# Adapter weight fold moved to three-pass split operands, and the last batch's feed-forward, add and store split into column halves

A Trainium2 kernel in raw Bass, reviewed for correctness before it was run.

## The reference

~~~python
import numpy as np
import jax
import jax.numpy as jnp
def _softmax(x, axis=-1):
    return jax.nn.softmax(x, axis=axis)
def _gelu(x):
    return jax.nn.gelu(x, approximate=True)
def _silu(x):
    return jax.nn.silu(x)
def _sigmoid(x):
    return jax.nn.sigmoid(x)
def _layernorm(x, axis=-1, eps=1e-05):
    m = jnp.mean(x, axis=axis, keepdims=True)
    v = jnp.var(x, axis=axis, keepdims=True)
    return (x - m) / jnp.sqrt(v + eps)
def _scatter_add(tgt, idx, src, axis=0):
    return tgt.at[idx].add(src)
def _segment_sum(src, seg, n):
    return jax.ops.segment_sum(src, seg, n)
kernel_name = 'mk_flamingo_gated_d2_seqx_r8_3d45a7'
def setup_inputs(seed: int=0):
    np.random.seed(seed)
    _w = jnp.asarray
    def _rec_inputs():
        import jax
        import jax.numpy as jnp
        _rk = jax.random.key(seed)
        x = -0.000125 + 0.9999 * jax.random.normal(jax.random.fold_in(_rk, 1), (8, 128, 512), jnp.float32)
        _lenS = 128 - jax.random.randint(jax.random.fold_in(_rk, 7), (8,), 0, max(1, 128 // 4) + 1, jnp.int32)
        _lenS2 = 128 - jax.random.randint(jax.random.fold_in(_rk, 8), (8,), 0, max(1, 128 // 4) + 1, jnp.int32)
        _ctx_4096P = jax.random.normal(jax.random.fold_in(_rk, 11), (8, 16, 512), jnp.float32)
        _ctx_4096c = jax.random.dirichlet(jax.random.fold_in(_rk, 511), 0.3 * jnp.ones((16,), jnp.float32), (8, 128))
        _ctx_4096t = jnp.einsum('bsk,bkd->bsd', _ctx_4096c, _ctx_4096P)
        _ctx_4096t = _ctx_4096t * jax.lax.rsqrt(jnp.mean(jnp.square(_ctx_4096t)) + 1e-12) * 0.953939
        ctx_4096 = -1.52775e-05 + 0.999936 * (_ctx_4096t + 0.3 * jax.random.normal(jax.random.fold_in(_rk, 611), (8, 128, 512), jnp.float32))
        _validS = jnp.arange(128)[None, :] < _lenS[:, None]
        _validS2 = jnp.arange(128)[None, :] < _lenS2[:, None]
        _causal = jnp.tril(jnp.ones((128, 128), dtype=bool))
        mask_1x1xSxS2_ff0 = jnp.where(jnp.ones((1, 1, 128, 128), dtype=bool), 0.0, -1000000000.0).astype(jnp.float32)
        _g = jax.random.normal(jax.random.fold_in(_rk, 9001), (2, 2), jnp.float32)
        _g = jnp.sign(_g) * jnp.maximum(jnp.abs(_g), 1.0) + (_g == 0) * 1.0
        g_xattn = _g[0]
        g_ffn = _g[1]
        return (x, ctx_4096, mask_1x1xSxS2_ff0, g_xattn, g_ffn)
    x, ctx_4096, mask_1x1xSxS2_ff0, g_xattn, g_ffn = _rec_inputs()
    def _L0_xattn_setup():
        import jax, jax.numpy as jnp
        import numpy as np
        H = 8
        C = 2
        def _autocorrelation(Q, K, V):
            B, L, D = Q.shape
            d = D // H
            q = Q.reshape(B, L, H, d).transpose(0, 2, 1, 3)
            k = K.reshape(B, L, H, d).transpose(0, 2, 1, 3)
            v = V.reshape(B, L, H, d).transpose(0, 2, 1, 3)
            qf = jnp.fft.fft(q, axis=2)
            kf = jnp.fft.fft(k, axis=2)
            corr = jnp.fft.ifft(qf * jnp.conj(kf), axis=2).real
            topk = int(C * np.log(L))
            w, idx = jax.lax.top_k(corr.transpose(0, 1, 3, 2), topk)
            w = jax.nn.softmax(w, axis=-1)
            pos = jnp.arange(L)[:, None]
            out = jnp.zeros_like(v)
            for i in range(topk):
                g = jnp.minimum(idx[:, :, None, :, i] + pos, L - 1)
                out = out + w[:, :, None, :, i] * jnp.take_along_axis(v, g, axis=2)
            return out.transpose(0, 2, 1, 3).reshape(B, L, D)
        key = jax.random.key(seed)
        k1, k2, k3 = jax.random.split(key, 3)
        B, L, D = (16, 64, 512)
        Q = jax.random.normal(k1, (B, L, D), dtype=jnp.float32)
        K = jax.random.normal(k2, (B, L, D), dtype=jnp.float32)
        V = jax.random.normal(k3, (B, L, D), dtype=jnp.float32)
        return {'Q': Q, 'K': K, 'V': V}
    _L0_xattn_all = _L0_xattn_setup()
    _L0_xattn_in = {k: v for k, v in _L0_xattn_all.items() if k in ()}
    del _L0_xattn_all
    def _L0_ffn_setup():
        import jax, jax.numpy as jnp
        import numpy as np
        BATCH, TOK, DIM, OUT = (4, 256, 512, 512)
        E, R, TOP_K = (8, 16, 2)
        SCALING = 16.0 / R
        key = jax.random.key(seed)
        ks = jax.random.split(key, 6)
        return {'x': jax.random.normal(ks[0], (BATCH, TOK, DIM), dtype=jnp.float32), 'W_base': jax.random.normal(ks[1], (OUT, DIM), dtype=jnp.float32) / np.sqrt(DIM), 'b_base': jax.random.normal(ks[2], (OUT,), dtype=jnp.float32) * 0.01, 'W_gate': jax.random.normal(ks[3], (E, DIM), dtype=jnp.float32) * 0.01, 'A': jax.random.normal(ks[4], (E, R, DIM), dtype=jnp.float32) / np.sqrt(DIM), 'B': jax.random.normal(ks[5], (OUT, OUT // OUT * R * 0 + R), dtype=jnp.float32)[None].repeat(E, 0) * 0.0 + jax.random.normal(ks[5], (E, OUT, R), dtype=jnp.float32) * 0.02}
    _L0_ffn_all = _L0_ffn_setup()
    _L0_ffn_in = {k: v for k, v in _L0_ffn_all.items() if k in ('W_base', 'b_base', 'W_gate', 'A', 'B')}
    del _L0_ffn_all
    def _L1_xattn_setup():
        import jax, jax.numpy as jnp
        import numpy as np
        B, Q, K, D = (1, 128, 6404, 512)
        H, KVH, HD = (32, 8, 128)
        GROUPS = H // KVH
        EPS = 1e-05
        def _rmsnorm(x, w):
            xf = x.astype(jnp.float32)
            var = jnp.mean(xf * xf, axis=-1, keepdims=True)
            return (xf * jax.lax.rsqrt(var + EPS)).astype(x.dtype) * w
        key = jax.random.key(seed)
        ks = jax.random.split(key, 8)
        s = 0.02
        return {'hidden_states': jax.random.normal(ks[0], (B, Q, D), jnp.float32), 'cross_attention_states': jax.random.normal(ks[1], (B, K, D), jnp.float32), 'attention_mask': jnp.zeros((B, 1, Q, K), jnp.float32), 'Wq': jax.random.normal(ks[2], (H * HD, D), jnp.float32) * s, 'Wk': jax.random.normal(ks[3], (KVH * HD, D), jnp.float32) * s, 'Wv': jax.random.normal(ks[4], (KVH * HD, D), jnp.float32) * s, 'Wo': jax.random.normal(ks[5], (D, H * HD), jnp.float32) * s, 'q_norm_w': jnp.ones((HD,), jnp.float32), 'k_norm_w': jnp.ones((HD,), jnp.float32)}
    _L1_xattn_all = _L1_xattn_setup()
    _L1_xattn_in = {k: v for k, v in _L1_xattn_all.items() if k in ('Wq', 'Wk', 'Wv', 'Wo', 'q_norm_w', 'k_norm_w')}
    del _L1_xattn_all
    def _L1_ffn_setup():
        import jax, jax.numpy as jnp
        import numpy as np
        B_, S, D_IN, D_OUT = (4, 256, 512, 512)
        N, RANK, ALPHA = (8, 16, 32)
        SCALE = ALPHA / RANK
        key = jax.random.key(seed)
        kx, ka, kb, kw, kbias = jax.random.split(key, 5)
        x = jax.random.normal(kx, (B_, S, D_IN), dtype=jnp.float32)
        lora_A = jax.random.normal(ka, (N, RANK, D_IN), dtype=jnp.float32) * (1.0 / np.sqrt(D_IN))
        lora_B = jax.random.normal(kb, (N, D_OUT, RANK), dtype=jnp.float32) * (1.0 / np.sqrt(RANK))
        W = jax.random.normal(kw, (D_OUT, D_IN), dtype=jnp.float32) * (1.0 / np.sqrt(D_IN))
        bias = jax.random.normal(kbias, (D_OUT,), dtype=jnp.float32) * 0.01
        lora_weights = jnp.full((N,), 1.0 / N, dtype=jnp.float32)
        return {'x': x, 'lora_A': lora_A, 'lora_B': lora_B, 'W': W, 'bias': bias, 'lora_weights': lora_weights}
    _L1_ffn_all = _L1_ffn_setup()
    _L1_ffn_in = {k: v for k, v in _L1_ffn_all.items() if k in ('lora_A', 'lora_B', 'W', 'bias', 'lora_weights')}
    del _L1_ffn_all
    return {'x': x, 'ctx_4096': ctx_4096, 'mask_1x1xSxS2_ff0': mask_1x1xSxS2_ff0, 'g_xattn': g_xattn, 'g_ffn': g_ffn, 'L0_ffn_W_base': _L0_ffn_in['W_base'], 'L0_ffn_b_base': _L0_ffn_in['b_base'], 'L0_ffn_W_gate': _L0_ffn_in['W_gate'], 'L0_ffn_A': _L0_ffn_in['A'], 'L0_ffn_B': _L0_ffn_in['B'], 'L1_xattn_Wq': _L1_xattn_in['Wq'], 'L1_xattn_Wk': _L1_xattn_in['Wk'], 'L1_xattn_Wv': _L1_xattn_in['Wv'], 'L1_xattn_Wo': _L1_xattn_in['Wo'], 'L1_xattn_q_norm_w': _L1_xattn_in['q_norm_w'], 'L1_xattn_k_norm_w': _L1_xattn_in['k_norm_w'], 'L1_ffn_lora_A': _L1_ffn_in['lora_A'], 'L1_ffn_lora_B': _L1_ffn_in['lora_B'], 'L1_ffn_W': _L1_ffn_in['W'], 'L1_ffn_bias': _L1_ffn_in['bias'], 'L1_ffn_lora_weights': _L1_ffn_in['lora_weights']}
def reference(x, ctx_4096, mask_1x1xSxS2_ff0, g_xattn, g_ffn, L0_ffn_W_base, L0_ffn_b_base, L0_ffn_W_gate, L0_ffn_A, L0_ffn_B, L1_xattn_Wq, L1_xattn_Wk, L1_xattn_Wv, L1_xattn_Wo, L1_xattn_q_norm_w, L1_xattn_k_norm_w, L1_ffn_lora_A, L1_ffn_lora_B, L1_ffn_W, L1_ffn_bias, L1_ffn_lora_weights):
    import jax
    import jax.numpy as jnp
    def _L0_xattn_ref(Q, K, V):
        import jax, jax.numpy as jnp
        import numpy as np
        H = 8
        C = 2
        def _autocorrelation(Q, K, V):
            B, L, D = Q.shape
            d = D // H
            q = Q.reshape(B, L, H, d).transpose(0, 2, 1, 3)
            k = K.reshape(B, L, H, d).transpose(0, 2, 1, 3)
            v = V.reshape(B, L, H, d).transpose(0, 2, 1, 3)
            qf = jnp.fft.fft(q, axis=2)
            kf = jnp.fft.fft(k, axis=2)
            corr = jnp.fft.ifft(qf * jnp.conj(kf), axis=2).real
            topk = int(C * np.log(L))
            w, idx = jax.lax.top_k(corr.transpose(0, 1, 3, 2), topk)
            w = jax.nn.softmax(w, axis=-1)
            pos = jnp.arange(L)[:, None]
            out = jnp.zeros_like(v)
            for i in range(topk):
                g = jnp.minimum(idx[:, :, None, :, i] + pos, L - 1)
                out = out + w[:, :, None, :, i] * jnp.take_along_axis(v, g, axis=2)
            return out.transpose(0, 2, 1, 3).reshape(B, L, D)
        return _autocorrelation(Q, K, V)
    def _L0_ffn_ref(x, W_base, b_base, W_gate, A, B):
        import jax, jax.numpy as jnp
        import numpy as np
        BATCH, TOK, DIM, OUT = (4, 256, 512, 512)
        E, R, TOP_K = (8, 16, 2)
        SCALING = 16.0 / R
        result = jnp.einsum('bnd,od->bno', x, W_base) + b_base
        logits = jnp.einsum('bnd,ed->bne', x, W_gate)
        probs = jax.nn.softmax(logits.astype(jnp.float32), axis=-1)
        top_p, top_i = jax.lax.top_k(probs, TOP_K)
        top_p = top_p / jnp.sum(top_p, axis=-1, keepdims=True)
        top_p = top_p.astype(x.dtype)
        route_w = jnp.sum(jax.nn.one_hot(top_i, E, dtype=x.dtype) * top_p[..., None], axis=-2)
        h = jnp.einsum('bnd,erd->bner', x, A)
        hw = h * route_w[..., None]
        delta = jnp.einsum('bner,eor->bno', hw, B)
        return result + delta * SCALING
    def _L1_xattn_ref(hidden_states, cross_attention_states, attention_mask, Wq, Wk, Wv, Wo, q_norm_w, k_norm_w):
        import jax, jax.numpy as jnp
        import numpy as np
        B, Q, K, D = (1, 128, 6404, 512)
        H, KVH, HD = (32, 8, 128)
        GROUPS = H // KVH
        EPS = 1e-05
        def _rmsnorm(x, w):
            xf = x.astype(jnp.float32)
            var = jnp.mean(xf * xf, axis=-1, keepdims=True)
            return (xf * jax.lax.rsqrt(var + EPS)).astype(x.dtype) * w
        bsz, q_len, _ = hidden_states.shape
        kv_len = cross_attention_states.shape[1]
        q = (hidden_states @ Wq.T).reshape(bsz, q_len, H, HD).transpose(0, 2, 1, 3)
        k = (cross_attention_states @ Wk.T).reshape(bsz, kv_len, KVH, HD).transpose(0, 2, 1, 3)
        v = (cross_attention_states @ Wv.T).reshape(bsz, kv_len, KVH, HD).transpose(0, 2, 1, 3)
        q = _rmsnorm(q, q_norm_w)
        k = jnp.repeat(k, GROUPS, axis=1)
        v = jnp.repeat(v, GROUPS, axis=1)
        k = _rmsnorm(k, k_norm_w)
        scale = 1.0 / np.sqrt(HD)
        scores = jnp.einsum('bhqd,bhkd->bhqk', q, k) * scale
        scores = scores + attention_mask[:, :, :, :kv_len]
        probs = jax.nn.softmax(scores.astype(jnp.float32), axis=-1).astype(q.dtype)
        out = jnp.einsum('bhqk,bhkd->bhqd', probs, v)
        out = out.transpose(0, 2, 1, 3).reshape(bsz, q_len, H * HD)
        return out @ Wo.T
    def _L1_ffn_ref(x, lora_A, lora_B, W, bias, lora_weights):
        import jax, jax.numpy as jnp
        import numpy as np
        B_, S, D_IN, D_OUT = (4, 256, 512, 512)
        N, RANK, ALPHA = (8, 16, 32)
        SCALE = ALPHA / RANK
        h = jnp.einsum('bsd,nrd->nbsr', x, lora_A)
        coef = (SCALE * lora_weights)[:, None, None]
        lora_out = jnp.einsum('nbsr,nor->bso', h, lora_B * coef)
        base = jnp.einsum('bsd,od->bso', x, W) + bias
        return base + lora_out
    x = x + jnp.tanh(g_xattn[0]) * _L0_xattn_ref(_layernorm(x, axis=-1), ctx_4096, ctx_4096)
    x = x + jnp.tanh(g_ffn[0]) * _L0_ffn_ref(_layernorm(x, axis=-1), L0_ffn_W_base, L0_ffn_b_base, L0_ffn_W_gate, L0_ffn_A, L0_ffn_B)
    x = x + jnp.tanh(g_xattn[1]) * _L1_xattn_ref(_layernorm(x, axis=-1), ctx_4096, mask_1x1xSxS2_ff0, L1_xattn_Wq, L1_xattn_Wk, L1_xattn_Wv, L1_xattn_Wo, L1_xattn_q_norm_w, L1_xattn_k_norm_w)
    x = x + jnp.tanh(g_ffn[1]) * _L1_ffn_ref(_layernorm(x, axis=-1), L1_ffn_lora_A, L1_ffn_lora_B, L1_ffn_W, L1_ffn_bias, L1_ffn_lora_weights)
    return x
_drawn_inputs = setup_inputs
def setup_inputs(seed=0):
    import zlib
    import numpy as np
    out = dict(_drawn_inputs(seed))
    spreads = {'g_ffn': (-1.0, 0.2),
     'L1_xattn_q_norm_w': (1.0, 0.6),
     'L1_xattn_k_norm_w': (1.0, 0.6),
     'L1_ffn_lora_weights': (0.125, 0.2)}
    factors = {'L0_ffn_b_base': 8.0, 'L1_ffn_bias': 8.0}
    for name, (base, spread) in spreads.items():
        noise = np.random.default_rng([zlib.crc32(name.encode()), seed]).standard_normal(out[name].shape)
        drawn = base * np.exp(spread * noise) if base else spread * noise
        out[name] = jnp.asarray(drawn.astype(out[name].dtype))
    for name, factor in factors.items():
        out[name] = (out[name] * factor).astype(out[name].dtype)
    return out
~~~

## The kernel before

This version passed the check below.

Parts that the change does not touch are left out, as marked.

~~~python
from contextlib import ExitStack
import concourse.bass as bass
from concourse import mybir
F32 = mybir.dt.float32
F32R = mybir.dt.float32r
ALU = mybir.AluOpType
ACT = mybir.ActivationFunctionType
AX = mybir.AxisListType
P = 128
B = 8
D = 512
CH = D // P
G = 8
HG = 4
E = 8
R = 16
ER = E * R
TOPK = 9
BL = P // 32
NEG = -(2.0 ** 127)
LN_EPS = 1e-5
RMS_EPS = 1e-5
(Q_FWD, K_FWD, V_ODD, W_RE, W_IM, C_INV1, C_INV2, O_INV1, O_INV2, IDENT) = range(10)
N_DFT = 10
# ... lines 25 to 32 left out
def flamingo_kernel(nc, x, ctx_n, ctx_t, mask, gates, dft_d, wbase_d, wag_d, bb_d, bcat_d,
                    wq_d, wkv_d, wo_d, qn_d, kn_d, lA_d, lB_d, lw_d, w1_d, b1_d, out):
    N = G * B
    RING = 4
    WKV_AT, WO_AT = 0, 3
    WQ_AT = {1: (0,), 2: (1,), 4: (2,), 5: (3,)}
    FIRST_WQ_AT = {4: (0, 1), 5: (2, 3)}
    FIRST_WKV_LOAD = 7
    FOLD = N - B
    STAT = N - B + 4
    with ExitStack() as top:
        def sem(name):
            return top.enter_context(nc.semaphore(name))
        def sb(name, shape, dt=F32):
            return top.enter_context(nc.sbuf_tensor(name, shape, dt))
        pair = [top.enter_context(nc.psum_tensor(f"pair{i}", [P, 1024], F32)) for i in range(4)]
        bank = [pair[i // 2][:, i % 2 * 512:(i % 2 + 1) * 512] for i in range(8)]
        with ExitStack() as first:
            def early(name, shape):
                return first.enter_context(nc.sbuf_tensor(name, shape, F32))
# ... lines 53 to 94 left out
        kT = sb("kT", [P, P])
        v_hi = sb("v_hi", [P, RING, P], F32R)
        v_lo = sb("v_lo", [P, RING, P], F32R)
        prob = sb("prob", [P, BL, P])
        wqk = sb("wqk", [P, 1])
        nmax = sb("nmax", [P, BL])
        esum = sb("esum", [P, BL])
        erec = sb("erec", [P, BL])
        lw = sb("lw", [P, 1])
        coef = sb("coef", [P, 1])
        d_stat = sb("d_stat", [P, 2, 6])
        d_mv = sb("d_mv", [P, 2, 2])
        d_rstd = sb("d_rstd", [P, 2])
        w1 = wq_raw
        lA, lBc = wkv_raw[:, 0:D], wkv_raw[:, D:2 * D]
        bg = wo_raw[:, 0, :]
        n3 = (wo_raw[:, 1, :], wo_raw[:, 2, :], wo_raw[:, 3, :])
        y = (wkv_raw[:, 0:D], wkv_raw[:, D:2 * D])
        we_hi, we_lo = cT_hi[:, :, 0:D], cT_lo[:, :, 0:D]
        tT_hi, tT_lo = nT_hi, nT_lo
        dft = sb("dft", [P, N_DFT, P])
        maskt = dft[:, 0:BL, :]
        with ExitStack() as routing:
            wag = routing.enter_context(nc.sbuf_tensor("wag", [P, CH, ER + E], F32))
        pTf = sb("pTf", [P, HG * P])
        sb("beside_pTf", [P, CH * (ER + E) - HG * P])
        gates_in = sb("gates_in", [P, 4])
        f_stat = sb("f_stat", [P, 6])
        f_mv = sb("f_mv", [P, 2])
        f_sc = sb("f_sc", [P, 2])
        top8 = sb("top8", [P, CH, 8])
# ... lines 126 to 162 left out
        def q_bank(n):
            return bank[2 * buf(n)]
        def kv_bank(n):
            return pair[buf(n)][:, HG * P:(HG + 2) * P]
        def qk_bank(n):
            return pair[buf(n)][:, 0:(HG + 1) * P].rearrange("p (h t) -> p h t", h=HG + 1)
        def v_bank(n):
            return pair[buf(n)][:, (HG + 1) * P:(HG + 2) * P]
        def queries(n, i):
            return qkT[n % 2][:, i, 0:HG, :].rearrange("p h y -> p (h y)")
        qk_dram = [nc.dram_tensor(f"qk_scratch{i}", (BL, P // BL, BL, (HG + 1) * P // BL), F32, kind="Internal").ap()
                   for i in range(2)]
        p_dram = [nc.dram_tensor(f"p_scratch{i}", (BL, P // BL, BL, HG * P // BL), F32, kind="Internal").ap()
                  for i in range(2)]
        t_bank, fold_bank, f_banks = bank[1], bank[1], (bank[2], bank[3])
        ld_g = sem("a_gates_loaded")
        CUTS = (0, 1, 3, B)
        ld_x = [sem(f"a_x_loaded{i}") for i in range(3)]
        ld_c = [sem(f"a_ctx_loaded{i}") for i in range(2)]
        ld_ct = sem("a_ctx_turned_loaded")
        ld_dft = [sem(f"a_dft_loaded{i}") for i in range(2)]
        ld_w = [sem(f"a_weights_loaded{i}") for i in range(4)]
        consts = sem("a_consts")
        zeros = sem("a_zeros")
        tanhed = sem("a_gates_tanh")
        bias_gated = sem("a_bias_gated")
        ident_done = sem("a_ident")
        f_stats = sem("a_f_stats")
        f_root = sem("a_f_root")
        f_norm = sem("a_f_norm")
        q_fwd = sem("a_q_transformed")
# ... lines 194 to 261 left out
        v_h = sem("c_v_high")
        y_add = sem("c_y_added")
        masked = sem("c_scores_masked")
        maxed = sem("c_max")
        p_l = sem("c_p_low")
        o_l = sem("c_o_low")
        recip = sem("c_sum_reciprocal")
        qk_ss = sem("c_qk_squares_summed")
        v_l = sem("c_v_low")
        qk_nat = sem("c_qk_normed")
        normed = sem("c_probs_normed")
        qk_eps = sem("c_qk_eps")
        qk_root = sem("c_qk_root")
        ld_d = [sem(f"d_loaded{i}") for i in range(5)]
        coefd = sem("d_coef")
        folded = sem("d_folded")
        we_sum = sem("d_weight_sum")
        we_h = sem("d_weight_high")
        we_l = sem("d_weight_low")
        d_stats = sem("d_stats")
        d_root = sem("d_root")
        d_norm = sem("d_norm")
        d_bias = sem("d_bias")
        turned = sem("d_turned")
        t_h = sem("d_turned_high")
        t_l = sem("d_turned_low")
        mm = sem("d_product")
        ysum = sem("d_y")
        stored = [sem("d_stored0"), sem("d_stored1")]
        PICK = 4
        WARM = 10
        ROUTE = 6
        H = P // 2
        def xb(b):
            return xres[:, b * D:(b + 1) * D]
        def has(b):
# ... lines 298 to 321 left out
        with nc.Block() as block:
            @block.sync
            def _(sp):
# ... lines 325 to 402 left out
                for n in range(-1, N + 1):
# ... lines 404 to 422 left out
                    if n == (G - 2) * B + WKV_AT + 1:
                        sp.dma_start(lw[:], lw_d[:]).then_inc(ld_d[2], 16)
                        sp.wait_ge(wkv_l, 2 * G)
                        sp.dma_start(lA, lA_d[:]).then_inc(ld_d[0], 16)
                        sp.dma_start(lBc, lB_d[:]).then_inc(ld_d[1], 16)
                    if n == (G - 2) * B + 6:
                        sp.wait_ge(wq_l, CH * G)
                        sp.dma_start(w1[:], w1_d[:]).then_inc(ld_d[3], 16)
                    if n == (G - 1) * B + WO_AT + 1:
                        sp.wait_ge(wo_l, HG * G)
                        sp.dma_start(bg, b1_d[:]).then_inc(ld_d[4], 16)
                for b in range(B):
                    sp.wait_ge(ysum, b + 1)
                    if b >= 2:
                        sp.wait_ge(stored[b % 2], 16 * (b // 2))
                    sp.dma_start(out[b], y[b % 2]).then_inc(stored[b % 2], 16)
                for i in range(2):
                    sp.wait_ge(stored[i], 16 * B // 2)
            @block.gpsimd
            def _(pool):
                pool.memset(prod1[:, 0:P], 0.0).then_inc(zeros, 1)
                pool.memset(neghalf[:], -0.5).then_inc(consts, 1)
                pool.memset(ninth[:], NEG).then_inc(consts, 1)
                pool.memset(lg[:], NEG).then_inc(consts, 1)
                pool.memset(two[:], NEG).then_inc(consts, 1)
                pool.memset(turn_sign[:], -1.0).then_inc(consts, 1)
                pool.wait_ge(consts, 5)
                pool.memset(turn_sign[0:1, :], 1.0).then_inc(consts, 1)
                def scale_and_shift(stats, root, norm, mv, sc, n):
                    pool.wait_ge(stats, 2 * n + 2)
                    pool.tensor_scalar(mv[:, 1:2], mv[:, 1:2], LN_EPS, None, ALU.add).then_inc(root, 1)
                    pool.wait_ge(root, 3 * n + 1)
                    need(pool, norm, n)
                    pool.tensor_tensor(sc[:, 0:1], mv[:, 1:2], neghalf[:, 0:1], ALU.pow).then_inc(root, 1)
                    pool.wait_ge(root, 3 * n + 2)
                    pool.tensor_scalar(sc[:, 1:2], mv[:, 0:1], sc[:, 0:1], -1.0, ALU.mult,
                                       ALU.mult).then_inc(root, 1)
                def f_scale(b):
                    scale_and_shift(f_stats, f_root, f_norm, f_mv, f_sc, b)
# ... lines 462 to 465 left out
                def low_turned_ctx(b):
                    here = slice(b * P, (b + 1) * P)
                    pool.wait_ge(ct_hi, b + 1)
                    pool.tensor_tensor(cT_lo[:, :, here], ctxt[:], cT_hi[:, :, here].bitcast(F32),
                                       ALU.subtract).then_inc(ct_lo, 1)
                def low_rows(b):
                    here = slice(b * P, (b + 1) * P)
                    pool.wait_ge(g_hi, b + 1)
                    pool.tensor_tensor(nT_lo[:, :, here], turned_rows(b).rearrange("p (c t) -> p c t", c=CH),
                                       nT_hi[:, :, here].bitcast(F32), ALU.subtract).then_inc(g_lo, 1)
                def add_bias(b):
                    if b == 0:
                        pool.wait_ge(bias_gated, 1)
                    pool.wait_ge(h_norm, b + 1)
                    pool.tensor_tensor(xb(b), xb(b), bb[:], ALU.add).then_inc(h_bias, 1)
                def lag_weights(b):
                    pool.wait_ge(picked, PICK * b + 4)
                    pool.tensor_tensor(wlagn[:], wlag[:], wrec[:].unsqueeze(2).broadcast_to([P, CH, P]),
                                       ALU.mult).then_inc(w_norm, 1)
                def sums(b):
                    pool.wait_ge(o_prod, 4 * b + 2)
                    pool.tensor_tensor(op[0][:], op[0][:], op[1][:], ALU.add).then_inc(o_sum, 1)
                    pool.wait_ge(o_prod, 4 * b + 4)
                    pool.tensor_tensor(op[2][:], op[2][:], op[3][:], ALU.add).then_inc(o_sum, 1)
                def low_wkv(g, halves=(0, 1)):
                    pool.wait_ge(wkv_h, g + 1)
                    for i in halves:
                        w = slice(i * D, (i + 1) * D)
                        pool.tensor_tensor(wkv_lo[g % 2][:, w], wkv_raw[:, w], wkv_hi[g % 2][:, w].bitcast(F32),
                                           ALU.subtract).then_inc(wkv_l, 1)
                def low_wq(g, c):
                    k = g % 2 * CH + c
# ... lines 498 to 502 left out
                    pool.tensor_tensor(wq_lo[k], wq_raw[:, c, :], wq_hi[k].bitcast(F32),
                                       ALU.subtract).then_inc(wq_l, 1)
                def low_wo(g, h):
                    pool.wait_ge(wo_h, HG * g + h + 1)
# ... lines 507 to 509 left out
                    pool.tensor_tensor(wo_lo[:, h, :], wo_raw[:, h, :], wo_hi[:, h, :].bitcast(F32),
                                       ALU.subtract).then_inc(wo_l, 1)
                def norm_probs(n):
                    need(pool, recip, n + 1)
                    pool.tensor_tensor(prob[:], prob[:], erec[:].unsqueeze(2).broadcast_to([P, BL, P]),
                                       ALU.mult).then_inc(normed, 1)
                def inverse_norms(n):
                    need(pool, qk_ss, n + 1)
                    pool.tensor_scalar(qkse[:], qkss[:], P * RMS_EPS, None, ALU.add).then_inc(qk_eps, 1)
                    need(pool, qk_eps, n + 1)
                    need(pool, qk_nat, n)
                    pool.tensor_tensor(qkr[:], qkse[:], neghalf[:, 0:HG + 1], ALU.pow).then_inc(qk_root, 1)
                def low_weights(c):
                    pool.wait_ge(we_h, c + 1)
                    pool.tensor_tensor(we_lo[:, c, :], w1[:, c, :], we_hi[:, c, :].bitcast(F32),
                                       ALU.subtract).then_inc(we_l, 1)
                def d_scale(b):
                    k = b % 2
                    pool.wait_ge(d_stats, 2 * b + 2)
                    pool.tensor_scalar(d_mv[:, k, 1:2], d_mv[:, k, 1:2], LN_EPS, None, ALU.add).then_inc(d_root, 1)
                    pool.wait_ge(d_root, 2 * b + 1)
                    pool.tensor_tensor(d_rstd[:, k:k + 1], d_mv[:, k, 1:2], neghalf[:, 0:1],
                                       ALU.pow).then_inc(d_root, 1)
                def last_bias(b):
                    pool.wait_ge(coefd, 3)
                    pool.wait_ge(d_norm, b + 1)
                    pool.tensor_tensor(xb(b), xb(b), bg, ALU.add).then_inc(d_bias, 1)
                def a_slot(b):
                    if b == 3:
                        low_wkv(0)
                    if b in (4, 5):
                        for c in (2 * b - 8, 2 * b - 7):
                            low_wq(0, c)
                    if b > 0:
                        low_turned_ctx(b)
                    lag_weights(b)
                    if b == 0:
                        f_scale(2)
                        low_turned_ctx(0)
                    if has(b - 2):
# ... lines 550 to 639 left out
            def _(act):
# ... lines 641 to 728 left out
                def scale_keys(n):
                    act.wait_ge(qk_in[n % 2], landed(n))
                    need(act, s_done, n)
                    act.activation(kT[:].rearrange("p (i y) -> p i y", i=BL), qkT[n % 2][:, :, HG, :], ACT.Copy,
                                   scale=wqk[:]).then_inc(k_h, 1)
                def high_v(n):
                    need(act, qkv_done, n + 1)
                    need(act, o_done, n - 3)
                    if n >= 3:
                        act.wait_ge(qk_nat, n + 1)
                    act.activation(v_hi[:, n % RING, :], v_bank(n), ACT.Copy).then_inc(v_h, 1)
                def high_batch(b):
                    act.wait_ge(turned, b + 1)
                    act.activation(tT_hi[:, :, b * P:(b + 1) * P], t_bank.rearrange("p (c t) -> p c t", c=CH),
                                   ACT.Copy).then_inc(t_h, 1)
                def high_weights(c):
                    act.wait_ge(we_sum, c + 1)
                    act.wait_ge(qkv_done, N - 4)
                    act.activation(we_hi[:, c, :], w1[:, c, :], ACT.Copy).then_inc(we_h, 1)
                def a_slot(b):
                    if has(b - 3):
# ... lines 750 to 806 left out
                def slot(n):
                    g, b, c = n // B, n % B, chunk(n, FOLD + 2)
                    if n > 4:
                        high_out(n - 3)
                    if n > B and b == WO_AT:
                        for h in range(1, HG):
                            high_wo(g, h)
                    if n > 4:
                        scale_keys(n)
                    high_probs(n - 2)
                    high_v(n + 1)
                    if wkv_at(n):
                        high_wkv(g + 1)
                    for k in wq_at(n):
                        high_wq(g + 1, k)
                    if c is not None:
                        high_weights(c)
                    squares(n + 2)
                    if n > B and b == WO_AT - 1:
                        high_wo(g, 0)
                    exponents(n)
                def last_slot(n):
                    if n == N - 3:
                        high_out(n - 3)
                        scale_keys(n)
                        high_probs(n - 2)
                        high_v(n + 1)
                        high_weights(CH - 1)
                        squares(n + 2)
                        high_batch(0)
                        scale_keys(n + 1)
                        exponents(n)
                    elif n == N - 2:
# ... lines 840 to 869 left out
                act.wait_ge(ld_g, 16)
                act.activation(gate[:], gates_in[:], ACT.Tanh).then_inc(tanhed, 1)
                copy_spectrum(1)
                lag_exponents(0)
# ... lines 874 to 902 left out
            def _(pe):
                def three_pass(out, l_hi, l_lo, r_hi, r_lo, start, stop):
                    pe.matmul(out, l_hi, r_hi, start=start, stop=False)
                    pe.matmul(out, l_hi, r_lo, start=False, stop=False)
# ... lines 907 to 910 left out
                def q_transform(b):
                    pe.wait_ge(f_norm, b + 1)
                    if b >= 2:
                        pe.wait_ge(picked, PICK * b - 1)
                    pe.matmul(q_spectrum(b), dft[:, Q_FWD, :], nx[:], start=True, stop=True).then_inc(q_fwd, 1)
                def ctx_transform(b):
                    pe.wait_ge(ld_c[b % 2], 16 * (b // 2) + 16)
                    need(pe, k_copied, 3 * b)
                    pe.matmul(k_bank, dft[:, K_FWD, :], ctxn[:, b % 2, :], start=True, stop=True).then_inc(k_fwd, 1)
                def ctx_odd(b):
                    need(pe, s_copied, 2 * b)
                    pe.matmul(odd_bank, dft[:, V_ODD, :], ctxn[:, b % 2, :], start=True, stop=True).then_inc(s_fwd, 1)
                def first_correlation():
                    for i, prod in enumerate((prod1, prod2)):
# ... lines 925 to 961 left out
                def lag_transforms(b):
                    pe.wait_ge(w_copied, b + 1)
                    need(pe, f_added, b)
                    pe.matmul(wr_bank, dft[:, W_RE, :], wT[:], start=True, stop=True).then_inc(w_fwd, 1)
                    pe.matmul(wi_bank, dft[:, W_IM, :], wT[:], start=True, stop=True).then_inc(w_fwd, 1)
                def turn_rows(b):
                    pe.wait_ge(h_norm, b + 1)
# ... lines 969 to 1035 left out
                def project_qkv(n):
                    project_q(n, range(CH))
                    project_kv(n).then_inc(qkv_done, 1)
                def project_out(n):
                    need(pe, o_h, n + 1)
# ... lines 1041 to 1050 left out
                        if h == HG - 1:
                            t.then_inc(y_done, 1)
                        elif n % B == B - 1:
                            t.then_inc(wo_free, 1)
                def probs_v(n):
                    need(pe, p_h, n + 1)
                    need(pe, p_l, n + 1)
                    need(pe, o_h, n)
                    need(pe, o_l, n)
                    if n == 0:
                        pe.wait_ge(h_added, B)
                    three_pass(o_bank, v_hi[:, n % RING, :], v_lo[:, n % RING, :],
                               pT_hi[:], pT_lo[:], True, True).then_inc(o_done, 1)
                def fold(c, n):
                    if c == 0:
                        pe.wait_ge(ld_d[0], 16)
                        pe.wait_ge(coefd, 2)
                    need(pe, we_sum, c)
                    pe.matmul(fold_bank, lA[:, c * P:(c + 1) * P], lBc, start=True, stop=True).then_inc(folded, 1)
                def turn_batch(b):
                    if b == 0:
                        pe.wait_ge(we_sum, CH)
                    pe.wait_ge(d_norm, b + 1)
                    if b >= 1:
                        pe.wait_ge(t_h, b)
                        pe.wait_ge(t_l, b)
                    for c in range(CH):
                        t = pe.transpose(t_bank[:, c * P:(c + 1) * P], n3[b % 3][:, c * P:(c + 1) * P], ident[:])
                    t.then_inc(turned, 1)
                def feed_forward(b, chunks=range(CH)):
                    if b == 0:
                        pe.wait_ge(we_l, CH)
                        pe.wait_ge(qk_nat, N - 1)
                        pe.wait_ge(v_h, N - 1)
                        pe.wait_ge(v_l, N - 1)
                    pe.wait_ge(t_h, b + 1)
                    pe.wait_ge(t_l, b + 1)
                    if b >= 2:
                        pe.wait_ge(ysum, b - 1)
                    for c in chunks:
                        t = three_pass(f_banks[b % 2], tT_hi[:, c, b * P:(b + 1) * P],
                                       tT_lo[:, c, b * P:(b + 1) * P], we_hi[:, c, :], we_lo[:, c, :],
                                       c == 0, c == CH - 1)
                    if chunks[-1] == CH - 1:
                        t.then_inc(mm, 1)
                def a_slot(b):
                    if has(b - 2):
# ... lines 1098 to 1127 left out
                def first_slot(n):
# ... lines 1129 to 1132 left out
                    if n == 3:
                        probs_v(0)
                    project_kv(n + 2).then_inc(qkv_done, 1)
                    if n == 2:
                        project_q(5, range(CH))
# ... lines 1138 to 1141 left out
                def slot(n):
                    if n == 4:
                        project_q(n + 2, range(CH))
                        probs_v(n - 3)
                        project_kv(n + 2).then_inc(qkv_done, 1)
                    else:
                        probs_v(n - 3)
# ... lines 1149 to 1153 left out
                def last_slot(n):
# ... lines 1155 to 1172 left out
                    elif n < N + 2:
                        probs_v(n - 3)
                        turn_batch(n - N + 3)
                        feed_forward(n - N + 2)
                        project_out(n - 3)
                    else:
                        probs_v(N - 1)
                        turn_batch(5)
                        feed_forward(4, (0, 1))
                        project_out(N - 1)
                        feed_forward(4, (2, 3))
                        turn_batch(6)
                        feed_forward(5)
                        turn_batch(7)
                        feed_forward(6)
                        feed_forward(7)
                pe.wait_ge(zeros, 1)
                for i in range(WARM):
                    pe.matmul(h_bank[:, 0:P], prod1[:, 0:P], prod1[:, 0:P], start=True, stop=True)
                pe.wait_ge(ld_dft[0], 16)
                ctx_transform(0)
                q_transform(0)
                ctx_odd(0)
                pe.wait_ge(ld_dft[1], 16)
                first_correlation()
                ctx_transform(1)
                q_transform(1)
                ctx_odd(1)
                keep_on(8)
                ctx_transform(2)
                for b in range(B - 1):
# ... lines 1204 to 1211 left out
                turn_rows(6)
                project_q(0, (3,)).then_inc(qkv_done, 1)
                router(6)
                base_products(6, (0, 1))
# ... lines 1216 to 1221 left out
                turn_rows(7)
                project_kv(1).then_inc(qkv_done, 1)
                router(7)
                turn_out(6)
                base_products(7)
                project_q(2, range(CH))
                turn_hw(7)
                project_kv(2).then_inc(qkv_done, 1)
                scores(0)
                slots(first_slot, slot, last_slot)
            @block.vector
            def _(dve):
# ... lines 1234 to 1236 left out
                def spread(b, stat, done):
                    need(dve, done, 2 * b)
                    dve.bn_stats(stat[:], xb(b)).then_inc(done, 1)
                def moments(b, stat, mv, done, root):
                    dve.wait_ge(done, 2 * b + 1)
# ... lines 1242 to 1252 left out
                def corr_product(b, i):
                    if i == 0:
                        dve.wait_ge(q_fwd, b + 1)
                    dve.wait_ge(k_copied, 3 * b + (1, 3)[i])
                    dve.tensor_tensor((prod1, prod2)[i][:], q_spectrum(b), spec(b)[:, i, :], ALU.mult).then_inc(c_prod, 1)
                def pick_lags(b):
                    dve.wait_ge(corr, b + 1)
# ... lines 1260 to 1282 left out
                def add_lagged(b):
                    dve.wait_ge(f_out, b + 1)
                    dve.scalar_tensor_tensor(xb(b), wr_bank, gate[:, 0:1], xb(b), ALU.mult, ALU.add).then_inc(f_added, 1)
                    dve.wait_ge(f_added, b + 1)
                    statistics(b, h_stat, h_mv, h_stats, h_root)
# ... lines 1288 to 1293 left out
                def out_products(b):
# ... lines 1295 to 1299 left out
                    dve.wait_ge(w_fwd, 2 * b + 1)
                    dve.tensor_tensor(op[0][:], wr_bank, re, ALU.mult).then_inc(o_prod, 1)
                    dve.wait_ge(w_fwd, 2 * b + 2)
                    dve.tensor_tensor(op[1][:], wi_bank, im, ALU.mult).then_inc(o_prod, 1)
                    dve.tensor_tensor(op[2][:], wr_bank, im, ALU.mult).then_inc(o_prod, 1)
                    dve.scalar_tensor_tensor(op[3][:], wi_bank, turn_sign[:], re, ALU.mult,
                                             ALU.mult).then_inc(o_prod, 1)
                def route_first(b):
                    n = ROUTE * b
# ... lines 1309 to 1312 left out
                def route_last(b):
# ... lines 1314 to 1323 left out
                    dve.scalar_tensor_tensor(hw[:].rearrange("p (e r) -> p e r", e=E),
                                             route_bank[:, 0:ER].rearrange("p (e r) -> p e r", e=E), rrec[:],
                                             rw[:].unsqueeze(2).broadcast_to([P, E, R]), ALU.mult,
                                             ALU.mult).then_inc(h_step, 1)
                def route(b):
                    route_first(b)
                    route_last(b)
                def add_out(n):
# ... lines 1332 to 1334 left out
                    dve.scalar_tensor_tensor(xb(b), y_bank, gate[:, 2:3], xb(b),
                                             ALU.mult, ALU.add).then_inc(y_add, 1)
                    if n + 4 >= STAT:
                        k = b % 2
                        dve.wait_ge(y_add, n + 1)
                        if b >= 2:
                            dve.wait_ge(d_norm, b - 1)
                        dve.bn_stats(d_stat[:, k, :], xb(b)).then_inc(d_stats, 1)
                        dve.wait_ge(d_stats, 2 * b + 1)
                        dve.bn_aggr(d_mv[:, k, :], d_stat[:, k, :]).then_inc(d_stats, 1)
                def mask_and_max(n):
                    need(dve, s_done, n + 1)
                    need(dve, exped, n)
                    dve.tensor_tensor(score[:], s_bank, maskt,
                                      ALU.add).then_inc(masked, 1)
                    need(dve, masked, n + 1)
                    dve.tensor_reduce(nmax[:], score[:], AX.X, ALU.max, negate=True).then_inc(maxed, 1)
                def low_probs(n):
                    need(dve, p_h, n + 1)
                    dve.tensor_tensor(pT_lo[:], pTf[:], pT_hi[:].bitcast(F32), ALU.subtract).then_inc(p_l, 1)
                def turn_probs(n):
                    need(dve, normed, n + 1)
# ... lines 1357 to 1360 left out
                def low_out(n):
                    need(dve, o_h, n + 1)
                    dve.tensor_tensor(oT_lo[:], o_bank, oT_hi[:].bitcast(F32), ALU.subtract).then_inc(o_l, 1)
                def reciprocals(n):
                    need(dve, exped, n + 1)
                    need(dve, normed, n)
                    dve.reciprocal(erec[:], esum[:]).then_inc(recip, 1)
                def sum_squares(n):
                    need(dve, qk_sq, n + 1)
                    need(dve, qk_eps, n)
                    dve.tensor_reduce(qkss[:], qksq[:], AX.X, ALU.add).then_inc(qk_ss, 1)
                def low_v(n):
                    need(dve, v_h, n + 1)
                    dve.tensor_tensor(v_lo[:, n % RING, :], v_bank(n), v_hi[:, n % RING, :].bitcast(F32),
                                      ALU.subtract).then_inc(v_l, 1)
                def scale_qk(n):
                    need(dve, qk_root, n + 1)
                    need(dve, qk_turned, n)
                    dve.tensor_tensor(qkn[:], qk_bank(n), qkr[:].unsqueeze(2).broadcast_to([P, HG + 1, P]),
                                      ALU.mult).then_inc(qk_nat, 1)
                def turn_qk(n):
                    need(dve, qk_nat, n + 1)
                    if n > 0:
                        dve.wait_ge(qk_out[(n - 1) % 2], BL * landed(n - 1))
                    dve.transpose(qk_blocks[:].rearrange("p (j h y) -> p h j y", j=BL, h=HG + 1),
                                  qkn[:].rearrange("p h (j z) -> p h j z", j=BL)).then_inc(qk_turned, 1)
                def add_batch(b):
                    dve.wait_ge(mm, b + 1)
                    dve.wait_ge(d_bias, b + 1)
                    if b >= 2:
                        dve.wait_ge(stored[b % 2], 16 * (b // 2))
                    dve.scalar_tensor_tensor(y[b % 2], f_banks[b % 2], gate[:, 3:4], xb(b),
                                             ALU.mult, ALU.add).then_inc(ysum, 1)
                def low_batch(b):
                    dve.wait_ge(t_h, b + 1)
                    dve.tensor_tensor(tT_lo[:, :, b * P:(b + 1) * P], t_bank.rearrange("p (c t) -> p c t", c=CH),
                                      tT_hi[:, :, b * P:(b + 1) * P].bitcast(F32), ALU.subtract).then_inc(t_l, 1)
                def norm_batch(b):
                    k = b % 2
                    if b == 0:
                        dve.wait_ge(wo_l, HG * G)
                    dve.wait_ge(d_root, 2 * b + 2)
                    if b >= 3:
                        dve.wait_ge(turned, b - 2)
                    dve.tensor_scalar(n3[b % 3], xb(b), d_mv[:, k, 0:1], d_rstd[:, k:k + 1],
                                      ALU.subtract, ALU.mult).then_inc(d_norm, 1)
                def constants():
                    dve.wait_ge(ld_dft[1], 16)
                    dve.tensor_copy(ident[:], dft[:, IDENT, :]).then_inc(ident_done, 1)
                    dve.wait_ge(tanhed, 1)
                    dve.wait_ge(ld_w[3], 16)
                    dve.tensor_scalar(bb[:], bb[:], gate[:, 1:2], None, ALU.mult).then_inc(bias_gated, 1)
                def a_slot(b):
                    pick_lags(b)
# ... lines 1415 to 1464 left out
                def slot(n):
                    c = chunk(n, FOLD)
                    reciprocals(n - 1)
                    if n > 4:
                        add_out(n - 4)
                        low_out(n - 3)
                    turn_probs(n - 1)
                    low_v(n + 1)
                    low_probs(n - 2)
                    if c is not None:
                        dve.wait_ge(ld_d[3], 16)
                        dve.wait_ge(folded, c + 1)
                        dve.tensor_tensor(w1[:, c, :], fold_bank, w1[:, c, :], ALU.add).then_inc(we_sum, 1)
                    sum_squares(n + 2)
                    mask_and_max(n)
                    scale_qk(n + 2)
                    turn_qk(n + 2)
                    if n == FOLD - 1:
                        dve.wait_ge(ld_d[1], 16)
                        dve.wait_ge(ld_d[2], 16)
                        dve.tensor_scalar(coef[:], lw[:], 2.0, None, ALU.mult).then_inc(coefd, 1)
                        dve.wait_ge(coefd, 1)
                        dve.tensor_scalar(lBc, lBc, coef[:], None, ALU.mult).then_inc(coefd, 1)
                    if n == STAT:
                        norm_batch(0)
                def last_slot(n):
                    if n == N - 3:
                        reciprocals(n - 1)
                        add_out(n - 4)
                        low_out(n - 3)
                        turn_probs(n - 1)
                        low_v(n + 1)
                        low_probs(n - 2)
                        norm_batch(1)
                        sum_squares(n + 2)
                        dve.wait_ge(ld_d[4], 16)
                        dve.tensor_scalar(bg, bg, gate[:, 3:4], None, ALU.mult).then_inc(coefd, 1)
                        low_batch(0)
                        mask_and_max(n)
# ... lines 1504 to 1539 left out
                        add_batch(2)
                        norm_batch(5)
                    else:
                        add_out(n - 4)
                        low_out(n - 3)
                        low_batch(5)
                        add_batch(3)
                        norm_batch(6)
                        add_out(N - 1)
                        add_batch(4)
                        low_batch(6)
                        norm_batch(7)
                        add_batch(5)
                        low_batch(7)
                        add_batch(6)
                        add_batch(7)
                dve.wait_ge(ld_x[0], 16)
                f_statistics(0)
                corr_product(0, 0)
                corr_product(0, 1)
                dve.wait_ge(ld_x[1], 16)
                f_statistics(1)
                for b in range(B - 1):
                    a_slot(b)
                pick_lags(7)
                add_lagged(6)
                add_routed(5)
                dve.wait_ge(ld_norm[0], 16)
                dve.wait_ge(ld_norm[1], 16)
                dve.tensor_scalar(wqk[:], norm_w[:, 0:1], float(P) ** 0.5, None, ALU.mult).then_inc(wqk_done, 1)
                out_products(7)
                dve.wait_ge(wqk_done, 1)
                dve.tensor_scalar(wqk[:], wqk[:], norm_w[:, 1:2], None, ALU.mult).then_inc(wqk_done, 1)
                sum_squares(0)
                low_v(0)
# ... lines 1575 to 1612 left out
def kernel(**inputs):
# ... lines 1614 to 1646 left out
    for name, v in laid.items():
        v = np.ascontiguousarray(v)
        arrays[f"in_{name}"] = v
        args.append(nc.dram_tensor(f"in_{name}", v.shape, mybir.dt.from_np(v.dtype), kind="ExternalInput").ap())
    args.append(nc.dram_tensor("out_0", (B, P, D), F32, kind="ExternalOutput").ap())
# ... lines 1652 to 1659 left out
~~~

## The change

The fold of the second layer's adapter factors into the base weight replaces one fp32 matmul with three reduced-precision passes over high and low parts. ScalarE makes the high parts, VectorE makes the low parts, and both go into the idle `wkv_hi[0]` and `wkv_lo[0]`, with the `coef` scaling absorbed into the split of the second factor. The last batch's feed-forward is computed as two 256-column halves in two PSUM banks. The add and store of the first half can then overlap the matmuls of the second, which shortens the kernel's tail.

~~~diff
--- before.py
+++ after.py
@@ -106,8 +106,10 @@
         d_mv = sb("d_mv", [P, 2, 2])
         d_rstd = sb("d_rstd", [P, 2])
         w1 = wq_raw
         lA, lBc = wkv_raw[:, 0:D], wkv_raw[:, D:2 * D]
+        lA_hi, lA_lo = wkv_hi[0][:, 0:D], wkv_lo[0][:, 0:D]
+        lB_hi, lB_lo = wkv_hi[0][:, D:2 * D], wkv_lo[0][:, D:2 * D]
         bg = wo_raw[:, 0, :]
         n3 = (wo_raw[:, 1, :], wo_raw[:, 2, :], wo_raw[:, 3, :])
         y = (wkv_raw[:, 0:D], wkv_raw[:, D:2 * D])
         we_hi, we_lo = cT_hi[:, :, 0:D], cT_lo[:, :, 0:D]
@@ -174,8 +176,10 @@
                    for i in range(2)]
         p_dram = [nc.dram_tensor(f"p_scratch{i}", (BL, P // BL, BL, HG * P // BL), F32, kind="Internal").ap()
                   for i in range(2)]
         t_bank, fold_bank, f_banks = bank[1], bank[1], (bank[2], bank[3])
+        halves = (slice(0, D // 2), slice(D // 2, D))
+        last_banks = (bank[3][:, 0:D // 2], bank[4][:, 0:D // 2])
         ld_g = sem("a_gates_loaded")
         CUTS = (0, 1, 3, B)
         ld_x = [sem(f"a_x_loaded{i}") for i in range(3)]
         ld_c = [sem(f"a_ctx_loaded{i}") for i in range(2)]
@@ -273,8 +277,9 @@
         qk_eps = sem("c_qk_eps")
         qk_root = sem("c_qk_root")
         ld_d = [sem(f"d_loaded{i}") for i in range(5)]
         coefd = sem("d_coef")
+        lA_split, lB_split = sem("d_first_factor_split"), sem("d_second_factor_split")
         folded = sem("d_folded")
         we_sum = sem("d_weight_sum")
         we_h = sem("d_weight_high")
         we_l = sem("d_weight_low")
@@ -434,11 +439,15 @@
                 for b in range(B):
                     sp.wait_ge(ysum, b + 1)
                     if b >= 2:
                         sp.wait_ge(stored[b % 2], 16 * (b // 2))
-                    sp.dma_start(out[b], y[b % 2]).then_inc(stored[b % 2], 16)
+                    if b < B - 1:
+                        sp.dma_start(out[b], y[b % 2]).then_inc(stored[b % 2], 16)
+                sp.dma_start(out[B - 1][:, halves[0]], y[1][:, halves[0]]).then_inc(stored[1], 16)
+                sp.wait_ge(ysum, B + 1)
+                sp.dma_start(out[B - 1][:, halves[1]], y[1][:, halves[1]]).then_inc(stored[1], 16)
                 for i in range(2):
-                    sp.wait_ge(stored[i], 16 * B // 2)
+                    sp.wait_ge(stored[i], 16 * (B // 2 + i))
             @block.gpsimd
             def _(pool):
                 pool.memset(prod1[:, 0:P], 0.0).then_inc(zeros, 1)
                 pool.memset(neghalf[:], -0.5).then_inc(consts, 1)
@@ -530,9 +539,9 @@
                     pool.wait_ge(d_root, 2 * b + 1)
                     pool.tensor_tensor(d_rstd[:, k:k + 1], d_mv[:, k, 1:2], neghalf[:, 0:1],
                                        ALU.pow).then_inc(d_root, 1)
                 def last_bias(b):
-                    pool.wait_ge(coefd, 3)
+                    pool.wait_ge(coefd, 2)
                     pool.wait_ge(d_norm, b + 1)
                     pool.tensor_tensor(xb(b), xb(b), bg, ALU.add).then_inc(d_bias, 1)
                 def a_slot(b):
                     if b == 3:
@@ -820,8 +829,16 @@
                     for k in wq_at(n):
                         high_wq(g + 1, k)
                     if c is not None:
                         high_weights(c)
+                    if n == FOLD - 2:
+                        act.wait_ge(ld_d[0], 16)
+                        act.wait_ge(qkv_done, FOLD)
+                        act.activation(lA_hi, lA, ACT.Copy).then_inc(lA_split, 1)
+                    if n == FOLD - 1:
+                        act.wait_ge(ld_d[1], 16)
+                        act.wait_ge(coefd, 1)
+                        act.activation(lB_hi, lBc, ACT.Copy, scale=coef[:]).then_inc(lB_split, 1)
                     squares(n + 2)
                     if n > B and b == WO_AT - 1:
                         high_wo(g, 0)
                     exponents(n)
@@ -1062,12 +1079,13 @@
                     three_pass(o_bank, v_hi[:, n % RING, :], v_lo[:, n % RING, :],
                                pT_hi[:], pT_lo[:], True, True).then_inc(o_done, 1)
                 def fold(c, n):
                     if c == 0:
-                        pe.wait_ge(ld_d[0], 16)
-                        pe.wait_ge(coefd, 2)
+                        pe.wait_ge(lA_split, 2)
+                        pe.wait_ge(lB_split, 2)
                     need(pe, we_sum, c)
-                    pe.matmul(fold_bank, lA[:, c * P:(c + 1) * P], lBc, start=True, stop=True).then_inc(folded, 1)
+                    w = slice(c * P, (c + 1) * P)
+                    three_pass(fold_bank, lA_hi[:, w], lA_lo[:, w], lB_hi, lB_lo, True, True).then_inc(folded, 1)
                 def turn_batch(b):
                     if b == 0:
                         pe.wait_ge(we_sum, CH)
                     pe.wait_ge(d_norm, b + 1)
@@ -1076,8 +1094,20 @@
                         pe.wait_ge(t_l, b)
                     for c in range(CH):
                         t = pe.transpose(t_bank[:, c * P:(c + 1) * P], n3[b % 3][:, c * P:(c + 1) * P], ident[:])
                     t.then_inc(turned, 1)
+                def last_feed_forward():
+                    b = B - 1
+                    pe.wait_ge(t_h, b + 1)
+                    pe.wait_ge(t_l, b + 1)
+                    pe.wait_ge(ysum, b - 1)
+                    pe.wait_ge(qk_nat, N)
+                    for half, out_half in zip(halves, last_banks):
+                        for c in range(CH):
+                            t = three_pass(out_half, tT_hi[:, c, b * P:(b + 1) * P],
+                                           tT_lo[:, c, b * P:(b + 1) * P], we_hi[:, c, half], we_lo[:, c, half],
+                                           c == 0, c == CH - 1)
+                        t.then_inc(mm, 1)
                 def feed_forward(b, chunks=range(CH)):
                     if b == 0:
                         pe.wait_ge(we_l, CH)
                         pe.wait_ge(qk_nat, N - 1)
@@ -1184,9 +1214,9 @@
                         turn_batch(6)
                         feed_forward(5)
                         turn_batch(7)
                         feed_forward(6)
-                        feed_forward(7)
+                        last_feed_forward()
                 pe.wait_ge(zeros, 1)
                 for i in range(WARM):
                     pe.matmul(h_bank[:, 0:P], prod1[:, 0:P], prod1[:, 0:P], start=True, stop=True)
                 pe.wait_ge(ld_dft[0], 16)
@@ -1390,8 +1420,16 @@
                     if b >= 2:
                         dve.wait_ge(stored[b % 2], 16 * (b // 2))
                     dve.scalar_tensor_tensor(y[b % 2], f_banks[b % 2], gate[:, 3:4], xb(b),
                                              ALU.mult, ALU.add).then_inc(ysum, 1)
+                def add_last_batch():
+                    b = B - 1
+                    dve.wait_ge(d_bias, b + 1)
+                    dve.wait_ge(stored[b % 2], 16 * (b // 2))
+                    for i, half in enumerate(halves):
+                        dve.wait_ge(mm, b + 1 + i)
+                        dve.scalar_tensor_tensor(y[b % 2][:, half], last_banks[i], gate[:, 3:4], xb(b)[:, half],
+                                                 ALU.mult, ALU.add).then_inc(ysum, 1)
                 def low_batch(b):
                     dve.wait_ge(t_h, b + 1)
                     dve.tensor_tensor(tT_lo[:, :, b * P:(b + 1) * P], t_bank.rearrange("p (c t) -> p c t", c=CH),
                                       tT_hi[:, :, b * P:(b + 1) * P].bitcast(F32), ALU.subtract).then_inc(t_l, 1)
@@ -1478,14 +1516,17 @@
                     sum_squares(n + 2)
                     mask_and_max(n)
                     scale_qk(n + 2)
                     turn_qk(n + 2)
-                    if n == FOLD - 1:
-                        dve.wait_ge(ld_d[1], 16)
+                    if n == FOLD - 2:
                         dve.wait_ge(ld_d[2], 16)
                         dve.tensor_scalar(coef[:], lw[:], 2.0, None, ALU.mult).then_inc(coefd, 1)
-                        dve.wait_ge(coefd, 1)
-                        dve.tensor_scalar(lBc, lBc, coef[:], None, ALU.mult).then_inc(coefd, 1)
+                        dve.wait_ge(lA_split, 1)
+                        dve.tensor_tensor(lA_lo, lA, lA_hi.bitcast(F32), ALU.subtract).then_inc(lA_split, 1)
+                    if n == FOLD - 1:
+                        dve.wait_ge(lB_split, 1)
+                        dve.scalar_tensor_tensor(lB_lo, lBc, coef[:], lB_hi.bitcast(F32), ALU.mult,
+                                                 ALU.subtract).then_inc(lB_split, 1)
                     if n == STAT:
                         norm_batch(0)
                 def last_slot(n):
                     if n == N - 3:
@@ -1551,9 +1592,9 @@
                         norm_batch(7)
                         add_batch(5)
                         low_batch(7)
                         add_batch(6)
-                        add_batch(7)
+                        add_last_batch()
                 dve.wait_ge(ld_x[0], 16)
                 f_statistics(0)
                 corr_product(0, 0)
                 corr_product(0, 1)
~~~

## The check

The check is the build for the chip, then a run in the instruction-level simulator with its race detector on. The run must end, and the outputs must be finite and agree with the reference within bounds. The ways it can end:

A. it passes
B. a data race: two accesses to the same memory (SBUF, PSUM or DRAM) that nothing orders, a PSUM bank conflict among them
C. a semaphore race: a wait that different increments can meet, or an increment or clear that is not ordered with a wait and can change what the wait sees
D. deadlock or hang: instructions wait on each other for ever, whether the build finds the cycle, the simulator stops, or the run times out
E. NaN or inf turns up in an output or on the way
F. wrong values: finite, but they differ from the reference by more than the check allows
G. a read of memory that was never written or still holds another tile's data, or an access out of bounds
H. the build refuses the kernel: no space, an operand or instruction that the hardware rules do not allow, or a check of the builder such as low-precision accumulation
I. the chip stops the program with an error

## The review, before the run

Constants: N = 64, FOLD = 56, B = 8, CH = 4.

**Reuse of `wkv_hi[0]` and `wkv_lo[0]`.** Group 6 (n = 48..55) is the last user of index 0; group 7 uses index 1. ScalarE waits `act.wait_ge(qkv_done, FOLD)`, so projections 0..55 have finished. PE projects n+2 in slot n, so the count is 56 after PE slot 53. `high_v(55)`, earlier in the same ScalarE slot, already needs it, so nothing new can block. Pool's `low_wkv(6)` precedes those projections. VectorE writes `lA_lo` after `lA_split` 1 and `lB_lo` after `lB_split` 1, so it inherits the ordering.

**Inputs of the split.** `lA` and `lBc` are loaded after `wkv_l` reaches 16. ScalarE waits `ld_d[0]` and `ld_d[1]`, and VectorE follows through the split semaphores. `coef` is written in VectorE slot 54 (`coefd` 1) and read by ScalarE after `coefd` 1. VectorE reads it again only after `lB_split` 1, so the same-engine read-after-write is ordered by a semaphore chain.

**`coefd` renumbering.** There are now two increments: `coef`, then the gated `bg`. `last_bias` waits for 2, which is right. `fold` no longer waits on it.

**`fold`.** `lA_split` and `lB_split` each go ScalarE 1, VectorE 2, and PE waits for 2. The first pass uses start=True, and `need(pe, we_sum, c)` still guards `fold_bank`. `lB_lo` is `lBc * coef - lB_hi`, and `lB_hi` is the rounded `lBc * coef`; the omitted low-by-low term is negligible.

**Deadlock.** ScalarE slot 55 waits for the end of VectorE slot 54. That needs ScalarE's `squares(56)` and `exponents(53)`, both issued earlier. VectorE slot 55 waits for `lB_split` 1, issued before `exponents(55)`. The last VectorE increment before `fold` is where `coefd` 2 used to be, at the end of slot 55. No cycle.

**`y` over `lA` and `lBc`.** `add_batch(0)` needs `mm`, which follows `we_l`, `we_sum`, `folded` and both splits. All readers are done.

**PSUM for the last batch.** `bank[3]` was last read by `add_batch(5)`, and `pe.wait_ge(ysum, b - 1)` waits for 6, exactly that. `bank[4]` deserves the least trust, since `buf`, `o_bank`, `s_bank` and `y_bank` are not shown. If it held the queries of n = 63, `pe.wait_ge(qk_nat, N)` covers `scale_qk(63)` and, through it, the squares. If it held an output bank, `add_out(N - 1)` precedes `add_batch(4)` on VectorE, so `ysum` 6 covers it too. The value bank of the same pair is `bank[5]`, which is not touched. By the Trainium skill's "PSUM — Partial Sum Buffer", a first matmul clears flags over the whole bank; each half has its own bank, so neither clears the other. VectorE reads half 0 in `bank[3]` while PE writes `bank[4]`, so the engines do not collide.

**Counts.** `mm`: seven whole batches, then 8 and 9; `add_last_batch` waits `b + 1 + i` = 8, 9. `ysum`: 7, then 8 and 9; SP waits 8 in the loop, then `B + 1` = 9. `stored[0]`: four stores, 64; final wait 64. `stored[1]`: three stores, 48, plus two halves, 80; final wait 16 * 5 = 80. The `stored[1]` wait for 48 in `add_last_batch` passes before either half store can be issued. The half stores share a semaphore in flight, but only the full total is waited on. The `qk_out` waits (`BL * landed`) already sum several stores on one semaphore.

**Last store.** The DMA of `y[1]` columns 0..255 runs while VectorE writes 256..511: disjoint bytes. The two DRAM destinations interleave by row but share no element.

**Shapes and rules.** `lA_hi[:, w]` is 128×128 and `lB_hi` is 128×512, one bank. The half outputs are 128×256. `wkv_hi[..][:, w].bitcast(F32)` and `ACT.Copy` with a pointer scale are forms already used. No SBUF is added, only two semaphores. The remaining build risk is the hidden declaration order of `wkv_hi` and `wkv_lo`.

Chances: A 92%, B 3%, C 1%, D 1%, E 0.3%, F 1%, G 0.5%, H 1%, I 0.2%.

Forecast: A

## The result

The version passed the check. It also gave the right result on a Trainium2 chip.

## Which parts matter

Each of these was run through the same check:

- the change without its part at lines 534 to 824 (from `pool.wait_ge(coefd, 3)`) of the kernel before: deadlocked ("DeadlockException: Deadlock detected! / simulate(): machine quiescent with 8 timeline(s) still parked — deadlock: /   core 0 I-11036: parked on SemWait { wait: SyncWait { sync_type: semaphore, id: 220, ant_name: Some("d_first_factor_split"), wait_mode: sem_ge_imm, wait_value: Some(1), wait_reg: None }, receive_overhead_ns: 7 }")

## Why

The version passed the check and gave the right result on the chip. The one partial run bears on the split handshake; the rest is reading of the code.

**The split handshake.** ScalarE makes the first increment with `act.activation(lA_hi, lA, ACT.Copy).then_inc(lA_split, 1)` in slot `FOLD - 2`, and the one for `lB_split` in slot `FOLD - 1`. VectorE waits for 1 in the same slots, writes the low part and makes the second increment. PE's `fold` waits for 2 on both, so it starts only when all four parts exist.

The run without lines 534 to 824 removed both ScalarE splits and put `coefd, 3` back. It deadlocked. The printed wait, value 1 on `d_first_factor_split`, matches only `dve.wait_ge(lA_split, 1)` in slot `FOLD - 2`. The increment it needs, from the `lA_hi` activation, had been removed.

In code order VectorE would meet `dve.wait_ge(lB_split, 1)` one slot later, and that provider was removed too, but VectorE stops at the first of the two. The message prints one of eight parked timelines; the other seven are not named. The `coefd` number went in the same run and is not tested alone. By reading, `coefd` now reaches only 2 (`coef`, then `bg`), so `pool.wait_ge(coefd, 3)` would never pass.

**Reused weight space.** `lA_hi` and `lB_hi` lie in `wkv_hi[0]`, the low parts in `wkv_lo[0]`. Even groups use index 0, so the last users are projections 48 to 55. `act.wait_ge(qkv_done, FOLD)` waits for 56 increments, projections 0 to 55. VectorE's writes come after `lA_split` or `lB_split` is 1, so they inherit the order. By reading, `high_v(55)`, earlier in the same ScalarE slot, already needs 56, so here the explicit wait states the order without adding to it.

**No cycle through `coef`.** ScalarE's wait `coefd` 1 in slot 55 needs the tail of VectorE slot 54. That tail needs `squares(56)` and `exponents(53)`, both earlier on ScalarE. VectorE's wait for `lA_split` 1 in slot 54 is met by an activation placed before ScalarE's `squares(n + 2)` of that slot.

**PSUM of the last batch.** The halves go to `bank[3]` and `bank[4]`. `pe.wait_ge(ysum, b - 1)` waits for 6, so `add_batch(5)`, the last reader of `bank[3]`, is done. By `q_bank`, `bank[4]` is the query bank of pair 2 if `buf`, which is not shown, takes the value 2; `pe.wait_ge(qk_nat, N)` waits for all 64 `scale_qk` reads. If it was an output bank instead, `ysum` 6 also covers `add_out(N - 1)`, which VectorE issues before `add_batch(4)`. Two banks also keep the second half's start from clearing the first half's flags, and keep VectorE's read off the bank PE is writing. Both halves in one bank would have brought PE and VectorE into it together (not run).

**Counts at the tail.** `mm` is 7 after whole batches, then 8 and 9, and `add_last_batch` waits `b + 1 + i`. `ysum` follows the same numbers; SP waits 8, then `B + 1` = 9. `stored[1]` gets three whole stores and two halves, 80, and SP waits `16 * (B // 2 + i)` = 80 for i = 1. Leaving the old 64 would let the program end with a half store in flight (not run).

**Numerics.** `lB_hi` is the rounded `lBc * coef`, and `lB_lo` subtracts it from the same product, so the scaling is applied once. The passing check covers the dropped low-by-low term within its bounds; its size was not reported.

## On a chip

This version also ran correctly on a Trainium2 chip, but a single reported result does not cover every DMA timing. The two half stores share `stored[1]`; the Trainium skill's "DMA: Bandwidth & Descriptors" says that an intermediate count does not tell which bytes have landed. By the code the last wait asks for the full 80, so it does not lean on such a count.

## The review in hindsight

The forecast of A was right. The step that carries most was the handshake line "`lA_split` and `lB_split` each go ScalarE 1, VectorE 2, and PE waits for 2". The partial run supports it: with ScalarE's half gone, the simulator parked on the wait for 1. The review also followed the renumbered `coefd` to its new total of 2, which the partial run changes together with the splits and so does not test alone.

Naming `bank[4]` as the least trusted place was sound. The review closed it under two readings of its earlier use, by `qk_nat` at 64 and by `add_out(N - 1)` preceding `add_batch(4)`, instead of assuming one. The tail counts, 80 for `stored[1]` and 9 for `mm` and `ysum`, were worked out with numbers.

One real but small flaw: "the omitted low-by-low term is negligible" was asserted with no estimate. The run agrees within the check's bounds, but the review gave no figure for the fold.

## What to carry to other kernels

When a change splits one instruction into steps on several engines, write out each new semaphore as provider, value and waiter, in code order; with ScalarE's two providers removed here (and the old `coefd` count put back), the kernel hung. When an increment is dropped or added on an existing semaphore, recount every wait on it, including those in functions far from the edit. When one output is cut into halves, recount the producer, consumer and store totals together, and put the halves in separate PSUM banks if one engine reads the first while PE writes the second.
